# A change to a kernel

A Trainium2 kernel in raw Bass for eight cores. Each change is traced through the code before it is run; then its result is given, and at the end why.

## The inputs

From the reference program:

~~~python
kernel_name = 'mk_seq_postln_d1_jaxref_1024_66a343'
def setup_inputs(seed: int = 0):
    np.random.seed(seed)
    _w = jnp.asarray
    def _L0_attn_setup():
        import jax, jax.numpy as jnp
        import numpy as np
        B, N, D, H, BS = (4, 4096, 1024, 16, 64)
        key = jax.random.key(seed)
        ks = jax.random.split(key, 5)
        s = 0.02
        w = lambda k: jax.random.normal(k, (D, D), dtype=jnp.float32) * s
        return {'x': jax.random.normal(ks[0], (B, N, D), dtype=jnp.float32), 'Wq': w(ks[1]), 'bq': jnp.zeros((D,), jnp.float32), 'Wk': w(ks[2]), 'bk': jnp.zeros((D,), jnp.float32), 'Wv': w(ks[3]), 'bv': jnp.zeros((D,), jnp.float32), 'Wo': w(ks[4]), 'bo': jnp.zeros((D,), jnp.float32), 'global_indices': jnp.array([0, N // BS - 1], dtype=jnp.int32)}
    _L0_attn_in = _L0_attn_setup()
    def _L0_ffn_setup():
        import jax, jax.numpy as jnp
        import numpy as np
        B, S, D, H, E, K = (4, 2048, 1024, 4096, 4, 2)
        key = jax.random.key(seed)
        ks = jax.random.split(key, 7)
        s1 = 1.0 / np.sqrt(D)
        s2 = 1.0 / np.sqrt(H)
        return {'x': jax.random.normal(ks[0], (B, S, D), jnp.float32), 'w1': jax.random.uniform(ks[1], (E, D, H), jnp.float32, -s1, s1), 'b1': jax.random.uniform(ks[2], (E, H), jnp.float32, -s1, s1), 'w2': jax.random.uniform(ks[3], (E, H, D), jnp.float32, -s2, s2), 'b2': jax.random.uniform(ks[4], (E, D), jnp.float32, -s2, s2), 'wr': jax.random.uniform(ks[5], (D, E), jnp.float32, -s1, s1), 'br': jax.random.uniform(ks[6], (E,), jnp.float32, -s1, s1)}
    _L0_ffn_in = _L0_ffn_setup()
    _d = {
        "L0_attn_x": _L0_attn_in["x"],
        "L0_attn_Wq": _L0_attn_in["Wq"],
        "L0_attn_bq": _L0_attn_in["bq"],
        "L0_attn_Wk": _L0_attn_in["Wk"],
        "L0_attn_bk": _L0_attn_in["bk"],
        "L0_attn_Wv": _L0_attn_in["Wv"],
        "L0_attn_bv": _L0_attn_in["bv"],
        "L0_attn_Wo": _L0_attn_in["Wo"],
        "L0_attn_bo": _L0_attn_in["bo"],
        "L0_attn_global_indices": _L0_attn_in["global_indices"],
        "L0_ffn_w1": _L0_ffn_in["w1"],
        "L0_ffn_b1": _L0_ffn_in["b1"],
        "L0_ffn_w2": _L0_ffn_in["w2"],
        "L0_ffn_b2": _L0_ffn_in["b2"],
        "L0_ffn_wr": _L0_ffn_in["wr"],
        "L0_ffn_br": _L0_ffn_in["br"],
    }
    _x0 = _d["L0_attn_x"]
    _d["L0_attn_x"] = jax.random.normal(jax.random.fold_in(jax.random.key(seed), 1), (16, 2048, 1024), dtype=_x0.dtype)
    del _x0
    return _d
~~~

## The kernel

This version passes the check below. Parts that the changes do not touch are left out, as marked.

~~~python
from contextlib import ExitStack
import numpy as np
import concourse.bass as bass
import concourse.mybir as mybir
from concourse.bass_utils import run_bass_kernel_spmd
F32 = mybir.dt.float32
BF16 = mybir.dt.bfloat16
U32 = mybir.dt.uint32
AF = mybir.ActivationFunctionType
ALU = mybir.AluOpType
AX = mybir.AxisListType
N_CORES = 8
B_CORE = 2
SEQ = 2048
D = 1024
# ... lines 16 to 19 left out
E = 4
HID = 4096
TOK = B_CORE * SEQ
NPR = 8
NCH = SEQ // 128
NBLK = TOK // 128
TILE = 512
# ... lines 27 to 29 left out
NQ = [4 if o == "F" else 2 for o in ORDER]
QC = [sum(NQ[:j]) for j in range(NT + 1)]
# ... lines 32 to 45 stand in the diff
    "w1_ld0", "w1_ld1", "w1_ld2", "w1_ld3", "w1_ld4", "w1_ld5", "w1_ld6", "w1_ld7",
    "w2_ld0", "w2_ld1", "w2_ld2", "w2_ld3", "w2_ld4", "w2_ld5", "w2_ld6", "w2_ld7",
# ... lines 48 to 52 left out
def build_program(g_gather, g_keep):
    NK = len(g_keep)
    nc = bass.Bass("TRN2", target_bir_lowering=False)
    def hbm(name, shape, dt, kind="Internal"):
        return nc.dram_tensor(name, shape, dt, kind=kind).ap()
    IN = "ExternalInput"
    x_h = hbm("x", [TOK, D], F32, IN)
    xT_h = hbm("xT", [B_CORE, 4, 128, 8 * 512], F32, IN)
    wqk_h = hbm("wqk", [NPR, 128, 2 * D], F32, IN)
    wv_h = hbm("wv", [128, 8 * D], F32, IN)
    wo_h = hbm("wo", [128, 8 * D], F32, IN)
    bqk_h = hbm("bqk", [128, 16], F32, IN)
# ... lines 65 to 70 stand in the diff
    w2_h = hbm("w2", [8, E * 128, 4096], F32, IN)
    b2_h = hbm("b2", [E, D], F32, IN)
    y_h = hbm("y", [TOK, D], F32, "ExternalOutput")
    w1s = [hbm(f"w1s{k}", [E * 128, 4096], BF16) for k in range(8)]
    w2s = [hbm(f"w2s{k}", [E * 128, 4096], BF16) for k in range(8)]
    xs = hbm("xs", [TOK + TRASH, D], BF16)
    acc = [hbm(f"acc{i}", [TOK + TRASH, 512], F32) for i in range(2)]
    vt = hbm("vt", [VT * TILE, 2], U32)
    vt8 = vt.rearrange("(r q) w -> r (q w)", q=4)
    vt4 = vt.rearrange("(r q) w -> r (q w)", q=2)
    es = ExitStack()
    S = {n: es.enter_context(nc.semaphore(n)) for n in SEMS}
    def sb(es_, name, shape, dtype):
        return es_.enter_context(nc.sbuf_tensor(name, shape, dtype))
    def psum(name, shape, dtype):
        return es.enter_context(nc.psum_tensor(name, shape, dtype))
    ident = sb(es, "ident", [128, 128], BF16)
    ltri = sb(es, "ltri", [128, 128], BF16)
    ones_bf = sb(es, "ones_bf", [128, 128], BF16)
    ones32 = sb(es, "ones32", [128, 128], F32)
    epsc = sb(es, "epsc", [128, 1], F32)
    br_b = sb(es, "br_b", [128, E], F32)
    wts4 = sb(es, "wts4", [128, E], F32)
    ebase = sb(es, "ebase", [128, E], F32)
    k512 = sb(es, "k512", [128, 8], F32)
    iotu = sb(es, "iotu", [128, NT], F32)
    bse = sb(es, "bse", [128, 16], F32)
    iotp = sb(es, "iotp", [128, 1], F32)
# ... lines 99 to 104 stand in the diff
    mcar = sb(es, "mcar", [128, E], F32)
    mcar_bf = sb(es, "mcar_bf", [128, E], BF16)
    rtt = [sb(es, f"rtt{i}", [128, 8 * E], F32) for i in range(6)]
    rts = [sb(es, f"rts{i}", [128, 8], F32) for i in range(8)]
    vidx = sb(es, "vidx", [128, NT], U32)
    widx = sb(es, "widx", [128, NT], U32)
    dum = sb(es, "dum", [1, 1], F32)
    tab = sb(es, "tab", [128, 2 * QC[NT]], U32)
    es_a = ExitStack()
    wv = sb(es_a, "wv_sb", [128, 8 * D], BF16)
# ... lines 115 to 119 left out
    wo = sb(es_a, "wo_sb", [128, 8 * D], BF16)
    ctx = sb(es_a, "ctx", [128, NCH * D], BF16)
# ... lines 122 to 127 left out
    bq8 = sb(es_a, "bq8", [128, 8], F32)
# ... lines 129 to 133 left out
    ctxT = [sb(es_a, f"ctxT{i}", [128, D], BF16) for i in range(2)]
    xr = [sb(es_a, f"xr{i}", [128, D], F32) for i in range(3)]
    xb16 = [sb(es_a, f"xb16_{i}", [128, D], BF16) for i in range(2)]
    junk = sb(es_a, "junk", [128, D], BF16)
    with ExitStack() as e1:
        P = [sb(e1, f"P{i}", [128, 640], BF16) for i in range(3)]
        PT = [sb(e1, f"PT{i}", [128, 640], BF16) for i in range(2)]
# ... lines 141 to 149 stand in the diff
    bo_p = [ctx[:, 4 * D:5 * D], ctx[:, 5 * D:6 * D], ctx[:, 6 * D:7 * D]]
    junkF = junk.bitcast(F32)
    es_f = ExitStack()
# ... lines 153 to 173 left out
    psV = psum("psV", [128, 512], F32)
# ... lines 175 to 180 stand in the diff
        return [q2 for q2 in range(n2) if max(0, 2 * NQ[j] - 1 - n2 + q2) == at]
# ... lines 182 to 185 left out
    POS = {}
    nbank = [0, 0]
    def put(key, bank):
        POS[key] = (bank, nbank[bank])
# ... lines 190 to 243 left out
        return (0, 64) if keep[0] % 2 == 0 else (64, 128)
# ... lines 245 to 250 stand in the diff
        sp.dma_start(vt.rearrange("(t p q) w -> p t (q w)", p=128, q=4),
                     vinit.rearrange("p (t k) -> p t k", k=8)).then_inc(S["init_st"], 16)
        sp.dma_start(xs[TOK:TOK + TRASH, :].rearrange("(q p) d -> p q d", p=128),
                     zrow[:, :].unsqueeze(1).broadcast_to([128, 4, D])).then_inc(S["init_st"], 16)
        for i in range(2):
# ... lines 256 to 291 stand in the diff
                     b1_h.rearrange("(e p) k -> p e k", p=128)).then_inc(S["b1a_ld"], 16)
        for i in range(32):
            e, k = i // 8, i % 8
            if i:
                sp.wait_ge(S["csm"], 8 * i)
            if i == 0:
                sp.wait_ge(S["cast0"], 16 * 16)
            if i == 8:
                sp.wait_ge(S["castr"], 48 * 16)
# ... lines 301 to 316 left out
    def run_gpsimd(gp):
# ... lines 318 to 356 left out
        gp.affine_select(out=ident[:, :], in_=ident[:, :], compare_op=ALU.not_equal, fill=1.0,
                         base=0, pattern=[[-1, 128]], channel_multiplier=1)
        gp.affine_select(out=ltri[:, :], in_=ones_bf[:, :], compare_op=ALU.is_gt, fill=0.0,
                         base=0, pattern=[[1, 128]], channel_multiplier=-1).then_inc(S["const"], 1)
        jobs = [(w, s, k, e) for e in range(E) for k in range(8)
                for w, s in ((w1_h, w1s), (w2_h, w2s))]
        def cast(i):
            src, dst, k, e = jobs[i]
# ... lines 365 to 370 stand in the diff
                n = NPR * b + pr
# ... lines 372 to 374 left out
                if pr == NPR - 1 and b + 1 < B_CORE:
# ... lines 376 to 396 stand in the diff
        def load_rows(j):
# ... lines 398 to 405 left out
        def load_b1(j):
            if j:
                gp.wait_ge(S["h_act"], 32 * (j - 1) + 1)
            gp.indirect_dma_start(b1g[j % 2][:, :], None, b1_h,
                                  bass.IndirectOffsetOnAxis(ap=widx[:, j:j + 1], axis=0)).then_inc(S["b1_ld"], 16)
        def load_w(dst, srcs, sem, k, j):
            gp.indirect_dma_start(dst[:, 4096 * k:4096 * k + 4096], None, srcs[k],
                                  bass.IndirectOffsetOnAxis(ap=widx[:, j:j + 1], axis=0)).then_inc(S[f"{sem}{k}"], 16)
# ... lines 414 to 423 stand in the diff
        gp.wait_ge(S["vt_st"], 16 * 64)
# ... lines 425 to 463 left out
    def run_tensor(pe):
# ... lines 465 to 470 left out
        def kq_half(n, tt, which, half):
# ... lines 472 to 478 left out
            for dc in range(4 * half, 4 * half + 4):
                mm = pe.matmul(psP[bank][:, :], kq_col(n, which, dc),
                               xT[:, 4096 * tt + 512 * dc:4096 * tt + 512 * dc + 512], start=dc == 0, stop=dc == 7)
            if half:
                mm.then_inc(S[f"pp_ps{bank}"], 1)
        def kq_tile(n, tt, which):
            kq_half(n, tt, which, 0)
# ... lines 486 to 491 stand in the diff
                               wv[:, D * dc + 512 * half:D * dc + 512 * half + 512], start=dc == 0, stop=dc == 7)
            mm.then_inc(S[f"pp_ps{bank}"], 1)
        def scores(n, c):
            G = 16 * n + c
            if c == 0:
                bank, m = POS[("k", n, 3)]
                pe.wait_ge(S[f"pp_ev{bank}"], m + 1)
# ... lines 499 to 523 left out
        def turn(n, c):
            G = 16 * n + c
# ... lines 526 to 530 left out
            for u in range(2):
# ... lines 532 to 538 left out
                mm = pe.matmul(psT[:, o + 192:o + 320], p[:, 192:320], ident[:, :], start=True, stop=True,
                               is_transpose=True)
            mm.then_inc(S["t_ps"], 1)
        def values(n, c):
            G = 16 * n + c
            pe.wait_ge(S["pt_ev"], G + 1)
            if G:
                pe.wait_ge(S["nrm"], G)
            if c == 0:
# ... lines 548 to 553 stand in the diff
                o = 130 * u
                cl, ch = (c - 1) % NCH, (c + 1) % NCH
                pe.matmul(psV[:, o:o + 65], t[:, 0:128], vcol(c, h), start=u == 0, stop=False)
                pe.matmul(psV[64:128, o:o + 65], t[0:64, 128:192], vcol(ch, h)[0:64, :], start=False, stop=False)
                pe.matmul(psV[0:64, o:o + 65], t[64:128, 128:192], vcol(cl, h)[64:128, :], start=False, stop=False)
                mm = pe.matmul(psV[:, o + 65:o + 130], t[:, 192:320], vg[:, 65 * h:65 * h + 65], start=False,
                               stop=u == 1)
            mm.then_inc(S["pv_ps"], 1)
# ... lines 562 to 590 left out
        def ctx_turn(k):
# ... lines 592 to 600 left out
            for f in range(8):
                mm = pe.matmul(psT[:, 128 * f:128 * f + 128], ctx[:, D * c + 128 * f:D * c + 128 * f + 128],
                               ident[:, :], start=True, stop=True, is_transpose=True)
            mm.then_inc(S["ct_ps"], 1)
        def out_proj(k):
            c = k % NCH
            pe.wait_ge(S["ct_ev"], k + 1)
# ... lines 608 to 611 left out
            else:
# ... lines 613 to 618 stand in the diff
                    pe.matmul(psS[:, o:o + 512], ctxT[k % 2][:, 128 * dc:128 * dc + 128],
                              wo[:, D * dc + 512 * half:D * dc + 512 * half + 512], start=dc == 0, stop=False)
                pe.matmul(psS[:, o:o + 512], ones_bf[:, :], bo3[:, 512 * half:512 * half + 512], start=False,
                          stop=True).then_inc(S["o_ps"], 1)
        def ranks(g):
            pe.wait_ge(S["rt_m"], g + 1)
# ... lines 625 to 648 stand in the diff
            for n in range(NPR * b, NPR * b + NPR):
# ... lines 650 to 684 left out
            for c in range(NCH):
                k = NCH * b + c
                if b + 1 < B_CORE:
                    v_tile(b + 1, c, 0)
                    v_tile(b + 1, c, 1)
# ... lines 690 to 700 stand in the diff
            if QC[j] + q:
                pe.wait_ge(S["ft_ev"], QC[j] + q)
            else:
                pe.wait_ge(S["ct_ev"], NBLK)
            for dc in range(8):
                mm = pe.matmul(psT[:, 128 * dc:128 * dc + 128], xg[:, D * q + 128 * dc:D * q + 128 * dc + 128],
                               ident[:, :], start=True, stop=True, is_transpose=True)
            mm.then_inc(S["ft_ps"], 1)
# ... lines 709 to 745 left out
        for half in range(2):
# ... lines 747 to 750 left out
    def run_scalar(ac):
        def q_evac(n, tt):
            bank, m = POS[("q", n, tt)]
            ac.wait_ge(S[f"pp_ps{bank}"], m + 1)
            if n == 0 and tt == 0:
                ac.wait_ge(S["bq8"], 1)
            ac.activation(qT[n % 2][:, 512 * tt:512 * tt + 512], psP[bank][:, :], AF.Identity,
                          bias=bq8[:, n % NPR:n % NPR + 1], scale=0.125).then_inc(S[f"pp_ev{bank}"], 1)
        def soft(n, c):
            G = 16 * n + c
# ... lines 761 to 768 stand in the diff
                              bias=nmx[G % 3][:, u:u + 1])
                a = ac.activation(P[G % 3][:, 320 * u + 192:320 * u + 320], psS[:, o + 192:o + 320], AF.Exp,
                                  bias=nmx[G % 3][:, 2 + u:3 + u])
            a.then_inc(S["exp"], 1)
        def turned(n, c):
            G = 16 * n + c
            ac.wait_ge(S["t_ps"], G + 1)
            if G >= 2:
                ac.wait_ge(S["pv_ps"], G - 1)
            ac.activation(PT[G % 2][:, :], psT[:, 0:640], AF.Copy).then_inc(S["pt_ev"], 1)
        def row_soft(n, i, j):
            R = NK * n + i
# ... lines 781 to 794 left out
        for b in range(B_CORE):
# ... lines 796 to 814 left out
            def ctx_turned(k):
                ac.wait_ge(S["ct_ps"], k + 1)
                if k >= 2:
                    ac.wait_ge(S["o_ps"], 2 * (k - 1))
                ac.activation(ctxT[k % 2][:, :], psT[:, :], AF.Copy).then_inc(S["ct_ev"], 1)
            ctx_turned(NCH * b)
            for c in range(NCH):
# ... lines 822 to 846 stand in the diff
            w = 128 * NQ[j]
# ... lines 848 to 851 left out
            for hc in range(32):
# ... lines 853 to 856 left out
                ac.activation(hT[:, TILE * hc:TILE * hc + w], psS[:, 512 * (m % 4):512 * (m % 4) + w], AF.Gelu,
                              bias=b1g[j % 2][:, hc:hc + 1]).then_inc(S["h_act"], 1)
        for half in range(2):
# ... lines 860 to 871 left out
    def run_vector(v):
# ... lines 873 to 908 left out
        def maxes(n, c):
            G = 16 * n + c
# ... lines 911 to 913 left out
            s3 = psS[:, 1024 * (G % 2):1024 * (G % 2) + 1024].rearrange("p (u k) -> p u k", k=512)
            v.reduce_max(nmx[G % 3][:, 0:2], s3[:, :, 0:192], AX.X, negate=True)
            v.reduce_max(nmx[G % 3][:, 2:4], s3[:, :, 192:320], AX.X, negate=True).then_inc(S["mx"], 1)
# ... lines 917 to 924 stand in the diff
            v.reciprocal(rzt[:, :].unsqueeze(2), o4[:, :, 64:65]).then_inc(S["rz"], 1)
            v.wait_ge(S["rz"], G + 1)
            if G >= 2:
                v.wait_ge(S["ctx"], G - 1)
            v.tensor_tensor(ntmp[G % 2][:, :].rearrange("p (k w) -> p k w", w=64), o4[:, :, 0:64],
                            rzt[:, :].unsqueeze(2).broadcast_to([128, 4, 64]), ALU.mult).then_inc(S["nrm"], 1)
            v.wait_ge(S["nrm"], G + 1)
            parts = plain_parts(c)
# ... lines 933 to 942 left out
        def row_max(n, i, j):
            R = NK * n + i
# ... lines 945 to 955 left out
        def row_turned(n, i, half):
            R = NK * n + i
            bank, m = POS[("rt", n, i, half)]
            v.wait_ge(S[f"pp_ps{bank}"], m + 1)
            if R:
                before = (n, i - 1) if i else (n - 1, NK - 1)
                bank2, m2 = POS[("rv", *before)]
                v.wait_ge(S[f"pp_ps{bank2}"], m2 + 1)
            v.tensor_copy(PT_row[:, 1024 * half:1024 * half + 1024], psPb[bank][:, :]).then_inc(S[f"pp_ev{bank}"], 1)
        def row_normal(n, i):
            R, g = NK * n + i, g_keep[i]
            bank, m = POS[("rv", n, i)]
            v.wait_ge(S[f"pp_ps{bank}"], m + 1)
            v.reciprocal(rrzt[:, :], psP[bank][:, 64:65]).then_inc(S["rrz"], 1)
            v.wait_ge(S["rrz"], R + 1)
            for u in range(2):
                o = D * (g // 2) + 128 * (n % NPR) + 64 * u
# ... lines 973 to 1043 stand in the diff
        v.wait_ge(S["cst_ld"], 32)
        v.tensor_scalar(bq8[:, :], bqk[:, 0:8], 0.125, None, ALU.mult).then_inc(S["bq8"], 1)
        for tt in range(4):
            k_evac(0, tt)
# ... lines 1048 to 1053 stand in the diff
            rest = bo_r if i else bo_b
            v.tensor_copy(bo_p[i], rest).then_inc(S["bo_s"], 1)
            v.wait_ge(S["bo_s"], 2 * i + 1)
            v.tensor_copy(bo3[32 * i:32 * i + 1, :], bo_p[i][32 * i:32 * i + 1, :]).then_inc(S["bo3"], 1)
            v.tensor_tensor(bo_r, rest, bo_p[i], ALU.subtract).then_inc(S["bo_s"], 1)
            v.wait_ge(S["bo_s"], 2 * i + 2)
        for c in range(8, NCH):
# ... lines 1061 to 1066 stand in the diff
            for n in range(NPR * b, NPR * b + NPR):
                for c in range(NCH):
                    if c + 2 < NCH:
# ... lines 1070 to 1075 stand in the diff
                        if part[1] == 3:
                            g_copies(part[0])
                    if NK and c == 2:
# ... lines 1079 to 1096 left out
            if b + 1 < B_CORE:
                for tt in range(4):
                    k_evac(NPR, tt)
# ... lines 1100 to 1134 stand in the diff
        ne, ln, cum, dl = rts[0], rts[1], rts[2], rts[3]
        c48 = rtt[0][:, 0:32].rearrange("p (e k) -> p e k", k=8)
        step(v.tensor_copy(ne[:, 0:E], psV[:, 0:E]))
        step(v.tensor_tensor(c48, ne[:, 0:E].unsqueeze(2).broadcast_to([128, E, 8]),
# ... lines 1139 to 1169 left out
        v.tensor_copy(vi3[:, :, 2:3], EJ[:, NFULL:NT].unsqueeze(2)).then_inc(S["idx"], 1)
# ... lines 1171 to 1175 left out
                          psT[:, :].rearrange("p (c t) -> p c t", t=128)).then_inc(S["ft_ev"], 1)
# ... lines 1177 to 1183 stand in the diff
        for q in range(NQ[0]):
# ... lines 1185 to 1257 left out
def kernel(L0_attn_x, L0_attn_Wq, L0_attn_bq, L0_attn_Wk, L0_attn_bk,
# ... lines 1259 to 1265 left out
    def f32(a):
        return np.ascontiguousarray(a, dtype=np.float32)
# ... lines 1268 to 1274 left out
    common = {
        "wqk": f32(wqk.transpose(3, 0, 1, 2, 4).reshape(NPR, 128, 2 * D)),
        "wv": by_part(L0_attn_Wv).reshape(128, 8 * D),
        "wo": by_part(L0_attn_Wo).reshape(128, 8 * D),
        "bqk": f32(np.concatenate([f32(L0_attn_bq).reshape(8, 128).T, f32(L0_attn_bk).reshape(8, 128).T], axis=1)),
# ... lines 1280 to 1285 stand in the diff
        "w2": f32(w2.reshape(8, E * 128, 4096)),
# ... lines 1287 to 1293 left out
        in_maps.append(dict(common, x=f32(shard.reshape(TOK, D)), xT=xT))
# ... lines 1295 to 1298 left out
~~~

## The check

Each version is built for the chip and then run in the instruction-level simulator with its race detector on. The run must end, and the outputs must be finite and agree with the reference within bounds. A version can fail by a data race, a semaphore race, a deadlock, NaN or inf, wrong values, a read of memory that it has not written, or a refusal by the build. The simulator fills memory that was never written with NaN and refuses most reads of bytes that still belong to an earlier tile. The race detector takes semaphore waits and drains, with what follows from them, as order. Queue order serves between TensorE's matmuls and transposes, except in the row-tile case below; on another engine it does not order a compute instruction's write after an earlier compute instruction's read, whatever the distance. It also counts as data races, when nothing orders them, two engines on one PSUM bank and 32-partition quadrant, reads included; two matmuls from different row tiles of one tiling mode into one bank and quadrant; and two Pool instructions in which different Q7 cores both read or both write the same 16 partitions, the cores being counted from each operand's start partition. A wait on an engine's compute instruction covers its earlier compute instructions. Most reads of SBUF or PSUM bytes last written under another tensor's name are refused, padding included.

## Change 1, to the kernel above

~~~diff
--- before.py
+++ after.py
@@ -32,14 +32,17 @@
 CS_HC = (1, 3, 4, 6, 7)
 CAP = TOK
 VT = 40
+GROUPS = ((0, 8), (8, 8), (16, 8), (24, 6), (30, 2))
+XLD = [(kind, NCH * b + c) for b in range(B_CORE) for kind in "wo" for c in range(NCH)]
+XIDX = {key: i for i, key in enumerate(XLD)}
 TRASH = 512
 SEMS = (
     "const", "vi", "cst_ld", "bo_ld", "bvb_ld", "wv_ld", "wo_ld", "wqk_ld0", "wqk_ld1",
-    "xt_ld0", "xt_ld1", "xt_ld2", "xt_ld3", "bq8", "init_st", "wrb_ld",
+    "xt_ld0", "xt_ld1", "xt_ld2", "xt_ld3", "bq8", "init_st", "wrb_ld", "rp_ld", "won_ld", "sm3", "wo_ps", "wow", "xws", "lg_ps", "lg_rd",
     "pp_ps0", "pp_ps1", "pp_ev0", "pp_ev1", "vg_cp", "g_cp", "gq_cp",
     "s_ps", "mx", "exp", "t_ps", "pt_ev", "pv_ps", "rz", "nrm", "ctx",
     "rmx", "rrz",
-    "ct_ps", "ct_ev", "o_ps", "r_add", "bst", "agg", "lnv", "rstd", "nmr", "x1", "lgt",
+    "ct_ps", "ct_ev", "o_ps", "r_add", "bst", "agg", "lnv", "rstd", "nmr", "x1",
     "xr_ld0", "xr_ld1", "xr_ld2", "bo_s", "bo3", "cvt", "acc_st0", "acc_st1", "acc_st2", "xs_st0", "xs_st1",
     "rt", "rt_m", "rt_d", "rt_e", "rk_ps", "rt_i", "mc", "vt_st", "cn_ps", "idx", "cz",
     "cast0", "castr",
@@ -65,6 +68,9 @@
     bv_h = hbm("bv", [D], F32, IN)
     bo_h = hbm("bo", [D], F32, IN)
     wr_h = hbm("wr", [E * D], F32, IN)
+    wrp_h = hbm("wrp", [128, 8 * E], F32, IN)
+    won_h = hbm("won", [128, 8 * D], F32, IN)
+    bop_h = hbm("bop", [128, 8], F32, IN)
     br_h = hbm("br", [E], F32, IN)
     w1_h = hbm("w1", [8, E * 128, 4096], F32, IN)
     b1_h = hbm("b1", [E * 128, 32], F32, IN)
@@ -99,6 +105,10 @@
     stat = [sb(es, f"stat{i}", [128, 12], F32) for i in range(2)]
     mv = [sb(es, f"mv{i}", [128, 4], F32) for i in range(2)]
     lgr = sb(es, "lgr", [128, NBLK * E], F32)
+    xw = sb(es, "xw", [128, NBLK * E], F32)
+    mva = sb(es, "mva", [128, NBLK * 4], F32)
+    wow = sb(es, "wow", [128, 8 * 3 * E], BF16)
+    wb = sb(es, "wb", [128, 2 * E], F32)
     dd = sb(es, "dd", [128, NBLK * 4], U32)
     slot = sb(es, "slot", [128, NBLK * 2], U32)
     msel = sb(es, "msel", [128, 8 * E], BF16)
@@ -141,9 +151,16 @@
         P_row = sb(e1, "P_row", [128, SEQ], BF16)
         PT_row = sb(e1, "PT_row", [128, SEQ], BF16)
         ntmp = [sb(e1, f"ntmp{i}", [128, 256], F32) for i in range(2)]
-    with ExitStack() as e2:
-        wr_b = sb(e2, "wr_b", [128, E * D], F32)
     es_a.close()
+    wr_b = wv.bitcast(F32)
+    won = ctx[:, 8 * D:16 * D]
+    wrp = ctx.bitcast(F32)[:, 3584:3584 + 32]
+    bop = ctx.bitcast(F32)[:, 3616:3624]
+    sm = ctx.bitcast(F32)[:, 3624:3664]
+    smr = ctx.bitcast(F32)[:, 3664:3704]
+    sm3 = ctx[:, 7424:7544]
+    wof = ctx.bitcast(F32)[:, 3800:3832]
+    wor = ctx.bitcast(F32)[:, 3840:3872]
     vinit = junk.bitcast(U32)[:, 0:VT * 8]
     zrow = xb16[0]
     bo_b, bo_r = ctx.bitcast(F32)[:, 0:D], ctx.bitcast(F32)[:, D:2 * D]
@@ -175,6 +192,11 @@
     gateF = tab.bitcast(F32)
     ddF = dd.bitcast(F32)
     NPAIRS = NPR * B_CORE
+    RANKS_AT = {}
+    for g, (k0, nb) in enumerate(GROUPS):
+        RANKS_AT.setdefault(min(k0 + nb + 1, k0 - k0 % NCH + NCH - 1), []).append(g)
+    def n_acc(i):
+        return sum(1 for j in range(i % 3, i + 1, 3) if XLD[j][0] == "o")
     def next_rows(j, hf, q):
         n2 = NQ[j + 1] if j + 1 < NT else 0
         at = NQ[j] * hf + q
@@ -245,6 +267,8 @@
     def run_sync(sp):
         sp.dma_start(bqk[:, :], bqk_h).then_inc(S["cst_ld"], 16)
         sp.dma_start(br_b[:, :], br_h.partition_broadcast(128)).then_inc(S["cst_ld"], 16)
+        sp.dma_start(wrp, wrp_h).then_inc(S["rp_ld"], 16)
+        sp.dma_start(bop, bop_h).then_inc(S["rp_ld"], 16)
         sp.wait_ge(S["xt_ld3"], 16)
         sp.dma_start(bo_b, bo_h.partition_broadcast(128)).then_inc(S["bo_ld"], 16)
         sp.wait_ge(S["vi"], 2)
@@ -256,36 +280,39 @@
             sp.dma_start(acc[i][TOK:TOK + TRASH, :].rearrange("(q p) d -> p q d", p=128),
                          zrow.bitcast(F32)[:, 0:512].unsqueeze(1).broadcast_to([128, 4, 512])
                          ).then_inc(S["init_st"], 16)
-        def load_x(k):
-            if k >= 3:
-                sp.wait_ge(S[f"acc_st{k % 3}"], 32 * (k // 3))
-                sp.wait_ge(S["lgt"], E * (k - 2))
-            sp.dma_start(xr[k % 3][:, :], x_h[128 * k:128 * k + 128, :]).then_inc(S[f"xr_ld{k % 3}"], 16)
-        for k in range(3):
-            load_x(k)
+        def load_x(i):
+            if i >= 3:
+                kind, k = XLD[i - 3]
+                if kind == "w":
+                    sp.wait_ge(S["xws"], E * (k + 1))
+                else:
+                    sp.wait_ge(S[f"acc_st{i % 3}"], 32 * n_acc(i - 3))
+            k = XLD[i][1]
+            sp.dma_start(xr[i % 3][:, :], x_h[128 * k:128 * k + 128, :]).then_inc(S[f"xr_ld{i % 3}"], 16)
+        for i in range(3):
+            load_x(i)
         for b in range(B_CORE):
-            sp.wait_ge(S["pv_ps"], 128 * (b + 1))
-            sp.wait_ge(S["nrm"], 128 * (b + 1))
-            sp.wait_ge(S["ctx"], 128 * (b + 1))
-            if NK:
-                bank, m = POS[("rv", NPR * b + NPR - 1, NK - 1)]
-                sp.wait_ge(S[f"pp_ev{bank}"], m + 1)
+            for half in range(2):
+                bank, m = POS[("v", b, NCH - 1, half)]
+                sp.wait_ge(S[f"pp_ps{bank}"], m + 1)
             sp.dma_start(wr_b[:, :], wr_h.partition_broadcast(128)).then_inc(S["wrb_ld"], 16)
             for c in range(NCH):
+                load_x(XIDX["w", NCH * b + c] + 3)
+            for c in range(NCH):
                 k = NCH * b + c
+                i = XIDX["o", k]
                 sp.wait_ge(S["x1"], k + 1)
-                for i in range(2):
-                    sp.dma_start(acc[i][128 * k:128 * k + 128, :],
-                                 xr[k % 3][:, 512 * i:512 * i + 512]).then_inc(S[f"acc_st{k % 3}"], 16)
+                for h in range(2):
+                    sp.dma_start(acc[h][128 * k:128 * k + 128, :],
+                                 xr[i % 3][:, 512 * h:512 * h + 512]).then_inc(S[f"acc_st{i % 3}"], 16)
                 sp.wait_ge(S["cvt"], k + 1)
                 sp.dma_start(xs[128 * k:128 * k + 128, :], xb16[k % 2][:, :]).then_inc(S[f"xs_st{k % 2}"], 16)
-                if k + 3 < NBLK:
-                    load_x(k + 3)
+                if i + 3 < len(XLD):
+                    load_x(i + 3)
         sp.wait_ge(S["o_ps"], 2 * NBLK)
         sp.wait_ge(S["ct_ev"], NBLK)
-        sp.wait_ge(S["lgt"], E * NBLK)
         for i in range(3):
-            sp.wait_ge(S[f"acc_st{i}"], 32 * len(range(i, NBLK, 3)))
+            sp.wait_ge(S[f"acc_st{i}"], 32 * n_acc(len(XLD) - 3 + (i - len(XLD)) % 3))
         for i in range(2):
             sp.wait_ge(S[f"xs_st{i}"], 16 * 16)
         sp.dma_start(b1a[:, :].rearrange("p (e k) -> p e k", k=32),
@@ -365,6 +392,7 @@
             gp.dma_start(dst[k][128 * e:128 * e + 128, :],
                          src[k][128 * e:128 * e + 128, :]).then_inc(S["cast0" if e == 0 else "castr"], 16)
         load_wqk(1)
+        gp.dma_start(won, won_h).then_inc(S["won_ld"], 16)
         gp.dma_start(wo[:, :], wo_h).then_inc(S["wo_ld"], 16)
         for b in range(B_CORE):
             for pr in range(NPR):
@@ -376,21 +404,17 @@
                     bank, m = POS[("q", n, 3)]
                     gp.wait_ge(S[f"pp_ps{bank}"], m + 1)
                     load_xT(b + 1)
+                    gp.wait_ge(S["xws"], E * NCH * (b + 1))
+                    gp.dma_start(wv[:, :], wv_h).then_inc(S["wv_ld"], 16)
                 for i in range(4):
                     cast(4 * n + i)
-            for i in range(16):
-                if i == 0:
-                    gp.wait_ge(S["rt_i"], 2 * b + 1)
+            for g, (k0, nb) in enumerate(GROUPS):
+                if k0 // NCH == b:
+                    gp.wait_ge(S["rt_i"], g + 1)
                     gp.wait_ge(S["init_st"], 64)
-                j = 16 * 2 * b + i
-                gp.indirect_dma_start(vt, bass.IndirectOffsetOnAxis(ap=slot[:, j:j + 1], axis=0),
-                                      dd[:, 2 * j:2 * j + 2], None).then_inc(S["vt_st"], 16)
-            for i in range(16):
-                if i == 0:
-                    gp.wait_ge(S["rt_i"], 2 * b + 2)
-                j = 16 * (2 * b + 1) + i
-                gp.indirect_dma_start(vt, bass.IndirectOffsetOnAxis(ap=slot[:, j:j + 1], axis=0),
-                                      dd[:, 2 * j:2 * j + 2], None).then_inc(S["vt_st"], 16)
+                    for j in range(2 * k0, 2 * (k0 + nb)):
+                        gp.indirect_dma_start(vt, bass.IndirectOffsetOnAxis(ap=slot[:, j:j + 1], axis=0),
+                                              dd[:, 2 * j:2 * j + 2], None).then_inc(S["vt_st"], 16)
         def load_tab(j):
             gp.indirect_dma_start(tab[:, 2 * QC[j]:2 * QC[j + 1]], None, vt8 if NQ[j] == 4 else vt4,
                                   bass.IndirectOffsetOnAxis(ap=vidx[:, j:j + 1], axis=0)).then_inc(S["tab_ld"], 16)
@@ -414,10 +438,9 @@
         gp.wait_ge(S["idx"], 1)
         gp.wait_ge(S["cast0"], 16 * 16)
         gp.wait_ge(S["castr"], 48 * 16)
-        gp.wait_ge(S["lgt"], E * NBLK)
         gp.wait_ge(S["o_ps"], 2 * NBLK)
         for i in range(3):
-            gp.wait_ge(S[f"acc_st{i}"], 32 * len(range(i, NBLK, 3)))
+            gp.wait_ge(S[f"acc_st{i}"], 32 * n_acc(len(XLD) - 3 + (i - len(XLD)) % 3))
         for i in range(2):
             gp.wait_ge(S[f"xs_st{i}"], 16 * 16)
         load_w(w1sb, w1s, "w1_ld", 0, 0)
@@ -486,6 +509,8 @@
             kq_half(n, tt, which, 1)
         def v_tile(b, c, half):
             bank = claim(("v", b, c, half))
+            if c == 0 and half == 0:
+                pe.wait_ge(S["wv_ld"], 16 * (b + 1))
             for dc in range(8):
                 o = 4096 * (c // 4) + 512 * dc + 128 * (c % 4)
                 mm = pe.matmul(psP[bank][:, :], xT[:, o:o + 128],
@@ -548,6 +573,7 @@
                 pe.wait_ge(S["vg_cp"], n // NPR + 1)
                 if n == NPR:
                     pe.wait_ge(S["rt_i"], 2)
+                    pe.wait_ge(S["lg_rd"], NCH)
             for u in range(2):
                 h = 2 * (n % NPR) + u
                 t = PT[G % 2][:, 320 * u:320 * u + 320]
@@ -613,6 +639,15 @@
                 pe.wait_ge(S["r_add"], 2 * (k - 1))
             if k == 0:
                 pe.wait_ge(S["bo3"], 3)
+                pe.wait_ge(S["wow"], 1)
+            if k:
+                pe.wait_ge(S["lg_rd"], k)
+            for g in RANKS_AT.get(k - 1, ()):
+                pe.wait_ge(S["rt_i"], g + 1)
+            for dc in range(8):
+                mm = pe.matmul(psV[:, 288:300], ctxT[k % 2][:, 128 * dc:128 * dc + 128],
+                               wow[:, 12 * dc:12 * dc + 12], start=dc == 0, stop=dc == 7)
+            mm.then_inc(S["lg_ps"], 1)
             for half in range(2):
                 o = 1024 * (c % 2) + 512 * half
                 for dc in range(8):
@@ -625,24 +660,31 @@
             if g:
                 pe.wait_ge(S["mc"], g)
                 pe.wait_ge(S["rt_i"], g)
-            pe.wait_ge(S["nrm"], 128 * (g // 2 + 1))
-            r3 = psV[:, 0:32].rearrange("p (b e) -> p b e", e=E)
-            m3 = msel[:, :].rearrange("p (b e) -> p b e", e=E)
-            pe.matmul(psV[:, 0:32], ltri[:, :], msel[:, :], start=True, stop=False)
-            for i in range(8):
+            k0, nb = GROUPS[g]
+            pe.wait_ge(S["nrm"], 128 * (k0 // NCH + 1))
+            pe.wait_ge(S["lg_rd"], min(k0 + nb + 2, k0 - k0 % NCH + NCH))
+            pe.matmul(psV[:, 0:4 * nb], ltri[:, :], msel[:, 0:4 * nb], start=True, stop=False)
+            for i in range(nb):
                 pe.matmul(psV[:, 4 * i:4 * i + 4], ones_bf[:, :], mcar_bf[:, :], start=False, stop=False)
-            for i in range(7):
-                for i2 in range(i + 1, 8):
+            for i in range(nb - 1):
+                for i2 in range(i + 1, nb):
                     mm = pe.matmul(psV[:, 4 * i2:4 * i2 + 4], ones_bf[:, :], msel[:, 4 * i:4 * i + 4],
-                                   start=False, stop=i == 6)
+                                   start=False, stop=i == nb - 2)
             mm.then_inc(S["rk_ps"], 1)
         for tt in range(4):
             kq_tile(0, tt, 0)
             kq_tile(0, tt, 1)
-        pe.wait_ge(S["wv_ld"], 16)
         for c in range(NCH):
             v_tile(0, c, 0)
             v_tile(0, c, 1)
+        pe.wait_ge(S["won_ld"], 16)
+        pe.wait_ge(S["sm3"], 1)
+        for ic in range(8):
+            for oc in range(8):
+                pe.matmul(psV[:, 320 + 12 * ic:332 + 12 * ic], won[:, D * oc + 128 * ic:D * oc + 128 * ic + 128],
+                          sm3.rearrange("p (s k) -> p s k", k=40)[:, :, 4 * oc:4 * oc + 4], start=oc == 0, stop=oc == 7)
+        pe.matmul(psV[:, 416:440], ones_bf[:, :], sm3.rearrange("p (s k) -> p s k", k=40)[:, :, 32:40],
+                  start=True, stop=True).then_inc(S["wo_ps"], 1)
         for b in range(B_CORE):
             scores(NPR * b, 0)
             scores(NPR * b, 1)
@@ -690,11 +732,10 @@
                 if c + 1 < NCH:
                     ctx_turn(k + 1)
                 out_proj(k)
-                if c == 10:
-                    ranks(2 * b)
-            ranks(2 * b + 1)
-        pe.wait_ge(S["mc"], 4)
-        pe.wait_ge(S["rt_i"], 4)
+                for g in RANKS_AT.get(k, ()):
+                    ranks(g)
+        pe.wait_ge(S["mc"], len(GROUPS))
+        pe.wait_ge(S["rt_i"], len(GROUPS))
         pe.matmul(psV[:, 0:E], ones_bf[:, :], mcar_bf[:, :], start=True, stop=True).then_inc(S["cn_ps"], 1)
         def rows_turn(j, q):
             pe.wait_ge(S["xg_ld"], 16 * QC[j + 1])
@@ -761,8 +802,6 @@
             ac.wait_ge(S["mx"], G + 1)
             if G >= 3:
                 ac.wait_ge(S["t_ps"], G - 2)
-            if c == 0 and n == NPR:
-                ac.wait_ge(S["lgt"], E * NCH)
             for u in range(2):
                 o = 1024 * (G % 2) + 512 * u
                 ac.activation(P[G % 3][:, 320 * u:320 * u + 192], psS[:, o:o + 192], AF.Exp,
@@ -822,25 +861,24 @@
                 k = NCH * b + c
                 if c + 1 < NCH:
                     ctx_turned(k + 1)
-                i = k % 2
+                t = xr[XIDX["o", k] % 3]
+                m = 4 * k
                 ac.wait_ge(S["agg"], k + 1)
-                ac.activation(mv[i][:, 2:3], mv[i][:, 1:2], AF.Ln, bias=epsc[:, :]).then_inc(S["lnv"], 1)
+                ac.activation(mva[:, m + 2:m + 3], mva[:, m + 1:m + 2], AF.Ln, bias=epsc[:, :]).then_inc(S["lnv"], 1)
                 ac.wait_ge(S["lnv"], k + 1)
-                ac.activation(mv[i][:, 2:3], mv[i][:, 2:3], AF.Exp, scale=-0.5).then_inc(S["rstd"], 1)
+                ac.activation(mva[:, m + 2:m + 3], mva[:, m + 2:m + 3], AF.Exp, scale=-0.5).then_inc(S["rstd"], 1)
                 ac.wait_ge(S["nmr"], k + 1)
                 if k >= 2:
                     ac.wait_ge(S[f"xs_st{k % 2}"], 16 * (k // 2))
                 elif k == 0:
                     ac.wait_ge(S["init_st"], 64)
-                ac.activation(xb16[k % 2][:, :], xr[k % 3][:, :], AF.Identity, bias=mv[i][:, 3:4],
-                              scale=mv[i][:, 2:3]).then_inc(S["cvt"], 1)
-                ac.activation(xr[k % 3][:, :], xr[k % 3][:, :], AF.Identity, bias=mv[i][:, 3:4],
-                              scale=mv[i][:, 2:3]).then_inc(S["x1"], 1)
-                if c == 8:
-                    ac.wait_ge(S["rt_d"], 2 * b + 1)
-                    ac.activation(rts[5][:, :], rts[4][:, :], AF.Exp).then_inc(S["rt_e"], 1)
-            ac.wait_ge(S["rt_d"], 2 * b + 2)
-            ac.activation(rts[5][:, :], rts[4][:, :], AF.Exp).then_inc(S["rt_e"], 1)
+                ac.activation(xb16[k % 2][:, :], t[:, :], AF.Identity, bias=mva[:, m + 3:m + 4],
+                              scale=mva[:, m + 2:m + 3]).then_inc(S["cvt"], 1)
+                ac.activation(t[:, :], t[:, :], AF.Identity, bias=mva[:, m + 3:m + 4],
+                              scale=mva[:, m + 2:m + 3]).then_inc(S["x1"], 1)
+                for g in RANKS_AT.get(k, ()):
+                    ac.wait_ge(S["rt_d"], g + 1)
+                    ac.activation(rts[5][:, 0:GROUPS[g][1]], rts[4][:, 0:GROUPS[g][1]], AF.Exp).then_inc(S["rt_e"], 1)
         ac.wait_ge(S["b1a_ld"], 16)
         ac.activation(gb1a[:, :], b1a[:, :], AF.Gelu).then_inc(S["gb1a"], 1)
         for j in range(NT):
@@ -917,8 +955,6 @@
         def normal(n, c):
             G = 16 * n + c
             v.wait_ge(S["pv_ps"], G + 1)
-            if c == 0 and n == NPR:
-                v.wait_ge(S["lgt"], E * NCH)
             o4 = psV[:, 0:260].rearrange("p (k w) -> p k w", w=65)
             if G:
                 v.wait_ge(S["nrm"], G)
@@ -973,71 +1009,108 @@
                 cp = v.tensor_scalar(ctx[64 * (g % 2):64 * (g % 2) + 64, o:o + 64],
                                      psP[bank][64 * u:64 * u + 64, 0:64], rrzt[64 * u:64 * u + 64, :], None, ALU.mult)
             cp.then_inc(S[f"pp_ev{bank}"], 1)
-        def logits(k):
-            v.wait_ge(S["x1"], k + 1)
-            if k % NCH == 0:
-                v.wait_ge(S["wrb_ld"], 16 * (k // NCH + 1))
-            if k == 0:
+        def x_router(b, m):
+            k, e = NCH * b + m // E, m % E
+            i = XIDX["w", k]
+            v.wait_ge(S[f"xr_ld{i % 3}"], 16 * (i // 3 + 1))
+            if m == 0:
+                v.wait_ge(S["wrb_ld"], 16 * (b + 1))
+            if k == 0 and e == 0:
                 v.wait_ge(S["init_st"], 64)
-            for e in range(E):
-                if e or k:
-                    v.wait_ge(S["lgt"], E * k + e)
-                v.scalar_tensor_tensor(junk[:, :], xr[k % 3][:, :], 1.0, wr_b[:, D * e:D * e + D], ALU.mult,
-                                       ALU.mult, accum_out=lgr[:, E * k + e:E * k + e + 1]).then_inc(S["lgt"], 1)
+            else:
+                v.wait_ge(S["xws"], E * k + e)
+            v.scalar_tensor_tensor(junk[:, :], xr[i % 3][:, :], 1.0, wr_b[:, D * e:D * e + D], ALU.mult,
+                                   ALU.mult, accum_out=xw[:, E * k + e:E * k + e + 1]).then_inc(S["xws"], 1)
+        def in_three(parts, x, rest):
+            for i in range(3):
+                step(v.tensor_copy(parts[i], rest if i else x))
+                if i < 2:
+                    step(v.tensor_tensor(rest, rest if i else x, parts[i], ALU.subtract))
+        def router_small():
+            v.wait_ge(S["rp_ld"], 32)
+            step(v.tensor_copy(sm[:, 0:32], wrp))
+            w3 = wrp.rearrange("p (c e) -> p e c", e=E)
+            step(v.reduce_sum(sm[:, 32:36], w3, AX.X))
+            b3 = smr[:, 0:32].rearrange("p (e c) -> p e c", c=8)
+            step(v.tensor_tensor(b3, w3, bop.unsqueeze(1).broadcast_to([128, E, 8]), ALU.mult))
+            step(v.reduce_sum(sm[:, 36:40], b3, AX.X))
+            in_three([sm3[:, 40 * i:40 * i + 40] for i in range(3)], sm, smr)
+            v.memset(dum[:, :], 0.0).then_inc(S["sm3"], 1)
+        def router_out():
+            v.wait_ge(S["wo_ps"], 1)
+            step(v.reduce_sum(wof.rearrange("p (c e) -> p c e", e=E),
+                              psV[:, 320:416].rearrange("p (c s e) -> p c e s", s=3, e=E), AX.X))
+            step(v.reduce_sum(wb[:, :], psV[:, 416:440].rearrange("p (s k) -> p k s", s=3), AX.X))
+            w4 = wow[:, :].rearrange("p (c s e) -> p s c e", s=3, e=E)
+            in_three([w4[:, i] for i in range(3)], wof.rearrange("p (c e) -> p c e", e=E),
+                     wor.rearrange("p (c e) -> p c e", e=E))
+            v.memset(dum[:, :], 0.0).then_inc(S["wow"], 1)
         def step(op):
             nonlocal n_rt
             op.then_inc(S["rt"], 1)
             n_rt += 1
             v.wait_ge(S["rt"], n_rt)
-        def b84(t):
-            return t[:, :].rearrange("p (b e) -> p b e", e=E)
-        def wide(t):
-            return t[:, :].unsqueeze(2).broadcast_to([128, 8, E])
-        def each(t):
-            return t[:, :].unsqueeze(1).broadcast_to([128, 8, E])
         def choose(g):
+            k0, nb = GROUPS[g]
             if g:
                 v.wait_ge(S["rk_ps"], g)
                 v.wait_ge(S["rt_i"], g)
                 v.wait_ge(S["rt_e"], g)
-            v.wait_ge(S["lgt"], 8 * E * (g + 1))
+            v.wait_ge(S["lg_rd"], k0 + nb)
+            v.wait_ge(S["rstd"], k0 + nb)
+            def be(t):
+                return t[:, 0:E * nb].rearrange("p (b e) -> p b e", e=E)
+            def wide(t):
+                return t[:, 0:nb].unsqueeze(2).broadcast_to([128, nb, E])
+            def each(t):
+                return t[:, 0:E].unsqueeze(1).broadcast_to([128, nb, E])
             L, eq, sel1, L2, sel2, _ = rtt
             m1, mx, m2, mx2, df, e2, r1, g2 = rts
-            lg = lgr[:, 32 * g:32 * g + 32].rearrange("p (b e) -> p b e", e=E)
-            step(v.tensor_tensor(b84(L), lg, each(br_b), ALU.add))
-            step(v.reduce_max(m1[:, :], b84(L), AX.X))
-            step(v.tensor_tensor(b84(eq), b84(L), wide(m1), ALU.is_ge))
-            step(v.tensor_tensor(b84(eq), b84(eq), each(wts4), ALU.mult))
-            step(v.reduce_max(mx[:, :], b84(eq), AX.X))
-            step(v.tensor_tensor(b84(sel1), b84(eq), wide(mx), ALU.is_ge))
-            step(v.scalar_tensor_tensor(L2[:, :], sel1[:, :], -1e30, L[:, :], ALU.mult, ALU.add))
-            step(v.reduce_max(m2[:, :], b84(L2), AX.X))
-            step(v.tensor_tensor(b84(eq), b84(L2), wide(m2), ALU.is_ge))
-            step(v.tensor_tensor(b84(eq), b84(eq), each(wts4), ALU.mult))
-            step(v.reduce_max(mx2[:, :], b84(eq), AX.X))
-            step(v.tensor_tensor(b84(sel2), b84(eq), wide(mx2), ALU.is_ge))
-            v.tensor_tensor(msel[:, :], sel1[:, :], sel2[:, :], ALU.add).then_inc(S["rt_m"], 1)
-            v.tensor_tensor(df[:, :], m2[:, :], m1[:, :], ALU.subtract).then_inc(S["rt_d"], 1)
+            m4 = mva[:, 4 * k0:4 * (k0 + nb)].rearrange("p (b w) -> p b w", w=4)
+            q = slice(E * k0, E * (k0 + nb))
+            step(v.tensor_tensor(L[:, 0:E * nb], lgr[:, q], xw[:, q], ALU.add))
+            step(v.tensor_tensor(be(L), be(L), each(wb[:, E:2 * E]), ALU.add))
+            step(v.tensor_tensor(be(L2), m4[:, :, 0:1].broadcast_to([128, nb, E]), each(wb), ALU.mult))
+            step(v.tensor_tensor(be(L), be(L), be(L2), ALU.subtract))
+            step(v.tensor_tensor(be(L), be(L), m4[:, :, 2:3].broadcast_to([128, nb, E]), ALU.mult))
+            step(v.tensor_tensor(be(L), be(L), each(br_b), ALU.add))
+            step(v.reduce_max(m1[:, 0:nb], be(L), AX.X))
+            step(v.tensor_tensor(be(eq), be(L), wide(m1), ALU.is_ge))
+            step(v.tensor_tensor(be(eq), be(eq), each(wts4), ALU.mult))
+            step(v.reduce_max(mx[:, 0:nb], be(eq), AX.X))
+            step(v.tensor_tensor(be(sel1), be(eq), wide(mx), ALU.is_ge))
+            step(v.scalar_tensor_tensor(L2[:, 0:E * nb], sel1[:, 0:E * nb], -1e30, L[:, 0:E * nb], ALU.mult, ALU.add))
+            step(v.reduce_max(m2[:, 0:nb], be(L2), AX.X))
+            step(v.tensor_tensor(be(eq), be(L2), wide(m2), ALU.is_ge))
+            step(v.tensor_tensor(be(eq), be(eq), each(wts4), ALU.mult))
+            step(v.reduce_max(mx2[:, 0:nb], be(eq), AX.X))
+            step(v.tensor_tensor(be(sel2), be(eq), wide(mx2), ALU.is_ge))
+            v.tensor_tensor(msel[:, 0:E * nb], sel1[:, 0:E * nb], sel2[:, 0:E * nb], ALU.add).then_inc(S["rt_m"], 1)
+            v.tensor_tensor(df[:, 0:nb], m2[:, 0:nb], m1[:, 0:nb], ALU.subtract).then_inc(S["rt_d"], 1)
         def place(g):
+            k0, nb = GROUPS[g]
+            def be(t):
+                return t[:, 0:E * nb].rearrange("p (b e) -> p b e", e=E)
             L, eq, sel1, L2, sel2, vs = rtt
             m1, mx, m2, mx2, df, e2, r1, g2 = rts
             v.wait_ge(S["rt_e"], g + 1)
-            step(v.tensor_scalar(r1[:, :], e2[:, :], 1.0, None, ALU.add))
-            step(v.reciprocal(r1[:, :], r1[:, :]))
-            step(v.tensor_tensor(g2[:, :], e2[:, :], r1[:, :], ALU.mult))
-            d4 = ddF[:, 32 * g:32 * g + 32].rearrange("p (b k w) -> p b k w", k=2, w=2)
-            v.tensor_copy(d4[:, :, 0, 1], r1[:, :])
-            step(v.tensor_copy(d4[:, :, 1, 1], g2[:, :]))
+            step(v.tensor_scalar(r1[:, 0:nb], e2[:, 0:nb], 1.0, None, ALU.add))
+            step(v.reciprocal(r1[:, 0:nb], r1[:, 0:nb]))
+            step(v.tensor_tensor(g2[:, 0:nb], e2[:, 0:nb], r1[:, 0:nb], ALU.mult))
+            d4 = ddF[:, 4 * k0:4 * (k0 + nb)].rearrange("p (b k w) -> p b k w", k=2, w=2)
+            v.tensor_copy(d4[:, :, 0, 1], r1[:, 0:nb])
+            step(v.tensor_copy(d4[:, :, 1, 1], g2[:, 0:nb]))
             v.wait_ge(S["rk_ps"], g + 1)
-            step(v.tensor_tensor(b84(vs), psV[:, 0:32].rearrange("p (b e) -> p b e", e=E), each(ebase), ALU.add))
-            step(v.tensor_tensor(L[:, :], sel1[:, :], vs[:, :], ALU.mult))
-            step(v.reduce_sum(m1[:, :], b84(L), AX.X))
-            step(v.tensor_tensor(L[:, :], sel2[:, :], vs[:, :], ALU.mult))
-            step(v.reduce_sum(m2[:, :], b84(L), AX.X))
-            s3 = slot[:, 16 * g:16 * g + 16].rearrange("p (b k) -> p b k", k=2)
-            v.tensor_copy(s3[:, :, 0], m1[:, :])
-            v.tensor_copy(s3[:, :, 1], m2[:, :]).then_inc(S["rt_i"], 1)
-            step(v.reduce_sum(mx[:, 0:E], msel[:, :].rearrange("p (b e) -> p e b", e=E), AX.X))
+            step(v.tensor_tensor(be(vs), psV[:, 0:E * nb].rearrange("p (b e) -> p b e", e=E),
+                                 ebase[:, :].unsqueeze(1).broadcast_to([128, nb, E]), ALU.add))
+            step(v.tensor_tensor(L[:, 0:E * nb], sel1[:, 0:E * nb], vs[:, 0:E * nb], ALU.mult))
+            step(v.reduce_sum(m1[:, 0:nb], be(L), AX.X))
+            step(v.tensor_tensor(L[:, 0:E * nb], sel2[:, 0:E * nb], vs[:, 0:E * nb], ALU.mult))
+            step(v.reduce_sum(m2[:, 0:nb], be(L), AX.X))
+            s3 = slot[:, 2 * k0:2 * (k0 + nb)].rearrange("p (b k) -> p b k", k=2)
+            v.tensor_copy(s3[:, :, 0], m1[:, 0:nb])
+            v.tensor_copy(s3[:, :, 1], m2[:, 0:nb]).then_inc(S["rt_i"], 1)
+            step(v.reduce_sum(mx[:, 0:E], msel[:, 0:E * nb].rearrange("p (b e) -> p e b", e=E), AX.X))
             step(v.tensor_tensor(mcar[:, :], mcar[:, :], mx[:, 0:E], ALU.add))
             v.tensor_copy(mcar_bf[:, :], mcar[:, :]).then_inc(S["mc"], 1)
             v.wait_ge(S["mc"], g + 1)
@@ -1048,6 +1121,7 @@
         v.wait_ge(S["bvb_ld"], 16)
         for c in range(8):
             v_evac(0, c)
+        router_small()
         v.wait_ge(S["const"], 1)
         v.wait_ge(S["bo_ld"], 16)
         for i in range(3):
@@ -1061,6 +1135,7 @@
             v_evac(0, c)
         g_copies(0)
         vg_copies(0)
+        router_out()
         for b in range(B_CORE):
             maxes(NPR * b, 0)
             maxes(NPR * b, 1)
@@ -1070,6 +1145,9 @@
                         maxes(n, c + 2)
                     elif kq_in_pair(n):
                         maxes(n + 1, c + 2 - NCH)
+                    for m in range(E * NCH):
+                        if 7 * m // 4 == 16 * (n % NPR) + c:
+                            x_router(b, m)
                     part = kq_part(n, c)
                     if part and part[2] == 0 and part[3] == 1:
                         k_evac(part[0], part[1])
@@ -1100,35 +1178,36 @@
                 g_copies(NPR)
             for c in range(NCH):
                 k = NCH * b + c
-                i = k % 2
+                i, x = k % 2, XIDX["o", k]
                 if b + 1 < B_CORE:
                     v_evac(b + 1, c)
-                v.wait_ge(S[f"xr_ld{k % 3}"], 16 * (k // 3 + 1))
+                if c:
+                    for g in RANKS_AT.get(k - 1, ()):
+                        place(g)
+                v.wait_ge(S["lg_ps"], k + 1)
+                v.reduce_sum(lgr[:, E * k:E * k + E], psV[:, 288:300].rearrange(
+                    "p (s e) -> p e s", e=E), AX.X).then_inc(S["lg_rd"], 1)
+                v.wait_ge(S[f"xr_ld{x % 3}"], 16 * (x // 3 + 1))
                 for half in range(2):
                     v.wait_ge(S["o_ps"], 2 * k + half + 1)
                     o = 1024 * (c % 2) + 512 * half
-                    t = xr[k % 3][:, 512 * half:512 * half + 512]
+                    t = xr[x % 3][:, 512 * half:512 * half + 512]
                     v.tensor_tensor(t, psS[:, o:o + 512], t, ALU.add).then_inc(S["r_add"], 1)
                     v.wait_ge(S["r_add"], 2 * k + half + 1)
                     if k >= 2 and half == 0:
                         v.wait_ge(S["agg"], k - 1)
-                        v.wait_ge(S["x1"], k - 1)
                     v.bn_stats(stat[i][:, 6 * half:6 * half + 6], t).then_inc(S["bst"], 1)
                 v.wait_ge(S["bst"], 2 * k + 2)
-                v.bn_aggr(mv[i][:, 0:2], stat[i][:, :]).then_inc(S["agg"], 1)
-                if c:
-                    logits(k - 1)
+                v.bn_aggr(mva[:, 4 * k:4 * k + 2], stat[i][:, :]).then_inc(S["agg"], 1)
                 v.wait_ge(S["rstd"], k + 1)
                 v.wait_ge(S["agg"], k + 1)
-                v.scalar_tensor_tensor(mv[i][:, 3:4], mv[i][:, 0:1], -1.0, mv[i][:, 2:3], ALU.mult,
-                                       ALU.mult).then_inc(S["nmr"], 1)
-                if c == 8:
-                    choose(2 * b)
-                if c == 12:
-                    place(2 * b)
-            logits(NCH * b + NCH - 1)
-            choose(2 * b + 1)
-            place(2 * b + 1)
+                v.scalar_tensor_tensor(mva[:, 4 * k + 3:4 * k + 4], mva[:, 4 * k:4 * k + 1], -1.0,
+                                       mva[:, 4 * k + 2:4 * k + 3], ALU.mult, ALU.mult).then_inc(S["nmr"], 1)
+                for g, (k0, nb) in enumerate(GROUPS):
+                    if k == k0 + nb - 1:
+                        choose(g)
+            for g in RANKS_AT[NCH * b + NCH - 1]:
+                place(g)
             if b + 1 < B_CORE:
                 vg_copies(b + 1)
         v.wait_ge(S["cn_ps"], 1)
@@ -1177,7 +1256,7 @@
         n_cs = 0
         v.wait_ge(S["o_ps"], 2 * NBLK)
         for i in range(3):
-            v.wait_ge(S[f"acc_st{i}"], 32 * len(range(i, NBLK, 3)))
+            v.wait_ge(S[f"acc_st{i}"], 32 * n_acc(len(XLD) - 3 + (i - len(XLD)) % 3))
         for i in range(2):
             v.wait_ge(S[f"xs_st{i}"], 16 * 16)
         v.memset(cacc[:, :], 0.0).then_inc(S["cz"], 1)
@@ -1280,6 +1359,9 @@
         "bv": f32(L0_attn_bv),
         "bo": f32(L0_attn_bo),
         "wr": f32(f32(L0_ffn_wr).T.reshape(E * D)),
+        "wrp": f32(f32(L0_ffn_wr).reshape(8, 128, E).transpose(1, 0, 2).reshape(128, 8 * E)),
+        "won": f32(f32(L0_attn_Wo).reshape(8, 128, D).transpose(1, 0, 2).reshape(128, 8 * D)),
+        "bop": f32(f32(L0_attn_bo).reshape(8, 128).T),
         "br": f32(L0_ffn_br),
         "w1": f32(w1.reshape(8, E * 128, 4096)),
         "b1": f32(f32(L0_ffn_b1).reshape(E, 32, 128).transpose(0, 2, 1).reshape(E * 128, 32)),
~~~

### Trace

1. The diff, hunk by hunk.
   - Constants: `GROUPS`, `XLD`, `XIDX`; semaphores `rp_ld won_ld sm3 wo_ps wow xws lg_ps lg_rd` arrive and `lgt` goes.
   - HBM inputs `wrp`, `won`, `bop`. New SBUF `xw`, `mva`, `wow`, `wb`.
   - `wr_b` becomes a view of `wv`; `won`, `wrp`, `bop`, `sm`, `smr`, `sm3`, `wof`, `wor` are views of `ctx`.
   - `RANKS_AT` and `n_acc`.
   - Sync: loads of `wrp` and `bop`, each x block loaded twice (kinds "w" and "o"), `wr_b` gated on the last V tiles.
   - Pool: `won` load, second `wv` load, scatters per group.
   - TensorE: Wo·wr product into psV 320:440, logits into psV 288:300, `ranks` with group sizes.
   - ScalarE: `mva` for `mv`, exps at `RANKS_AT`.
   - VectorE: `x_router`, `router_small`, `router_out`, new `choose` and `place` with new call sites.
   - End waits use `n_acc`; host arrays are added.

2. Do the `ctx` views overlap? In fp32 columns: `bo_b` and `bo_r` take 0–2047, `bo_p` (bf16 4096–7167) 2048–3583, `wrp` 3584–3615, `bop` 3616–3623, `sm` 3624–3663, `smr` 3664–3703, `sm3` (bf16 7424–7543) 3712–3771, `wof` 3800–3831, `wor` 3840–3871, `won` from 4096. All are disjoint. VectorE passes `v.wait_ge(S["wo_ps"], 1)` in `router_out` before its attention loop, so its printed attention writes to `ctx` follow TensorE's reads of `won` and `sm3`.

3. Are `wv` and `wr_b` kept apart? 8·1024 bf16 equal 4·1024 fp32, so the size fits. Sync waits for `pp_ps` of V tile (b,15) in both halves before `wr_b` is loaded. Pool waits `xws >= 64` before reloading `wv`. `v_tile(1,0,0)` waits `wv_ld >= 32`. The cycle is closed by waits in both batches.

4. x slots. `XLD` holds w0–w15 at 0–15, o0–o15 at 16–31, w16–w31 at 32–47, o16–o31 at 48–63. Load 3 waits `xws >= 4`, load 16 waits for w13 (`xws >= 56`), load 19 waits for the two stores of index 16, and `cvt` is waited on before it. In batch 1 the last `load_x` is 63, from i=60. `x_router` hits turn 7m//4: m=0 gives 0, m=63 gives 110, below 128, and no two values coincide. The slots close.

5. psV, one bank. The router product is summed by VectorE in `router_out`. Could `values(0,0)` write meanwhile, since `vg_copies(0)` precedes `router_out`? It also waits `pt_ev >= 1`, which comes from `turned` on `t_ps`. The transposed P needs `soft`, which waits `mx`, and `maxes(0,0)` is issued after `router_out`. The wait lines of `turn` are left out, but `pt_ev` itself is printed. In the output phase, `out_proj(k)` waits `lg_rd >= k`, and `ranks(0)` waits min(10,16)=10. `out_proj(10)` waits `rt_i >= 1`, after `place(0)` has read psV. Batch 1 waits `rt_i >= 2` and `lg_rd >= 16`. The Trainium skill says a `first_mm` clears the bits of the bank, not the data; each group here finishes before the next one starts, so no partial sum is lost.

6. Values. The logit is rstd·(x·wr + ctx·W' + bo·wr − mean·Σwr) + br, and `choose` forms exactly that from `xw`, `lgr`, `wb[4:8]`, `wb[0:4]` and `mva`. The twelve columns run (s,e) in both products and the reductions take s. `by_part` is left out, so the orientation of `won` against `wo` cannot be confirmed here.

7. `RANKS_AT` by hand, with NCH=16:
   - g0 (0,8): min(9,15)=9.
   - g1 (8,8): min(17,15)=15.
   - g2 (16,8): min(25,31)=25.
   - g3 (24,6): min(31,31)=31.
   - g4 (30,2): min(33,31)=31.
   So `RANKS_AT[31]` is [3, 4].

8. When does VectorE run `choose` and `place`? `choose(g)` runs at the end of block k0+nb−1: k=7, 15, 23, 29, 31. `place(g)` runs at the start of block k when `RANKS_AT.get(k - 1, ())` names it, or after the loop through `RANKS_AT[NCH * b + NCH - 1]`.
   - g0 is placed at k=10, after `choose(0)` at 7 and before `choose(1)` at 15.
   - g1 is placed after batch 0, before `choose(2)` at 23.
   - g2 is placed at k=26, before `choose(3)` at 29.
   - g3 would need k−1=31 inside the loop, but k ends at 31. It is placed after the loop.
   - `choose(4)` runs inside the loop at k=31.

9. Can `choose(4)` proceed? It opens with `v.wait_ge(S["rk_ps"], g)`, `v.wait_ge(S["rt_i"], g)` and `v.wait_ge(S["rt_e"], g)` with g=4. The increment of `rt_i` is the last slot copy in `place`, one per call. By k=31 places 0, 1 and 2 have run, so `rt_i` is 3. The fourth increment comes from `place(3)`, which stands later on the same VectorE queue. Nothing ahead of the wait can supply it.

10. Could another engine raise `rt_i`? The printed use elsewhere is as waits only: Pool `rt_i >= g + 1`, TensorE before psV writes, and the end wait for `len(GROUPS)`=5, which agrees with five calls of one increment each. The other waits of `choose(4)` are met: TensorE runs `ranks(3)` after `out_proj(31)` (`rt_m` 4, `mc` 3, `rt_i` 3, `lg_rd` 32 all available), giving `rk_ps` 4, and ScalarE sees `rt_d` 4 and raises `rt_e` to 4. Then TensorE's `ranks(4)` waits `rt_m >= 5`, ScalarE waits `rt_d >= 5`, and Pool waits `rt_i >= 4`. All of these depend on VectorE, which is stuck.

11. Does the run get that far? The earlier groups pass, as in step 8: `place(0)` at k=10 finds `rk_ps` 1 because `ranks(0)` after `out_proj(9)` needs only `lg_rd` 10, which VectorE raised in block 9. `ranks(1)` needs `lg_rd` 16, raised in block 15 before `choose(1)` and `place(1)`. `place(2)` at k=26 follows `ranks(2)` after `out_proj(25)`, with `lg_rd` 26. No circular wait occurs before block 31.

12. Remaining places. `dum` is written by VectorE memsets, and its other users are left out. In `x_router`, `junk` is rewritten only after an `xws` wait, the first time after `init_st`. `mva` has four columns per block, so dropping the old `x1` wait before `bn_stats` leaves no reuse hazard. `n_acc` at the end gives 32 stores' worth split over three slots, matching the stores issued.

13. Weighing: the one certain fault, on every schedule, is the wait in `choose(4)` for `rt_i >= 4` ahead of `place(3)` on the same queue. The unseen orientation and the users of `dum` are only possibilities. The forecast is a hang in the last block of batch 1, with VectorE waiting on itself.

Verdict before the run: it deadlocks (chance of passing: 2 in 100).

### Result

The version deadlocked.

~~~text
DeadlockException: Deadlock detected!
simulate(): machine quiescent with 5 timeline(s) still parked — deadlock:
  Core 0: DVE waits for an instruction of its own.
  Core 0: DVE is stuck at I-36725 (EventSemaphore, just after kernel.py:1204): rt_i (Sem168) is 3 and must be >= 4. DVE I-36787 (TensorCopy, kernel.py:1112) would add 1, but comes 62 instructions after this wait, on the same engine; 1 more instruction would add to it.
  Core 0: PL is stuck at I-845 (EventSemaphore, just before kernel.py:416): rt_i (Sem168) is 3 and must be >= 4. DVE I-36787 (TensorCopy, kernel.py:1112) would add 1, but comes 62 instructions after I-36725, where DVE is stuck; 1 more instruction would add to it.
  Core 0: SP is stuck at I-358 (EventSemaphore, just before kernel.py:328): csm (Sem211) is 0 and must be >= 8. DVE I-36992 (TensorScalarPtr, kernel.py:1285) would add 1, but comes 267 instructions after I-36725, where DVE is stuck; 255 more instructions would add to it.
  Core 0: PE is stuck at I-14719 (EventSemaphore, just after kernel.py:671): rt_m (Sem164) is 4 and must be >= 5. DVE I-36763 (TensorTensor, kernel.py:1088) would add 1, but comes 38 instructions after I-36725, where DVE is stuck.
  Core 0: ACT is stuck at I-30092 (EventSemaphore, just before kernel.py:881): rt_d (Sem165) is 4 and must be >= 5. DVE I-36764 (TensorTensor, kernel.py:1089) would add 1, but comes 39 instructions after I-36725, where DVE is stuck.
~~~

## Trying a fix

Step 9 found this fault: DVE's stuck wait is `rt_i >= 4` in `choose(4)`, and the TensorCopy 62 instructions later is the increment in `place(3)`. The PL, PE and ACT waits follow from it. `place(3)` must precede `choose(4)`, after `ranks(3)`.

~~~diff
--- before.py
+++ after.py
@@ -1205,7 +1205,9 @@
                                        mva[:, 4 * k + 2:4 * k + 3], ALU.mult, ALU.mult).then_inc(S["nmr"], 1)
                 for g, (k0, nb) in enumerate(GROUPS):
-                    if k == k0 + nb - 1:
+                    if k == k0 + nb - 1 and g - 1 not in RANKS_AT[NCH * b + NCH - 1]:
                         choose(g)
             for g in RANKS_AT[NCH * b + NCH - 1]:
+                if g - 1 in RANKS_AT[NCH * b + NCH - 1]:
+                    choose(g)
                 place(g)
             if b + 1 < B_CORE:
~~~

VectorE now ends batch 1 with place(3), choose(4), place(4). TensorE's ranks(3) and ScalarE's fourth exp need only choose(3), so place(3) can proceed; choose(4) then feeds the fifth of each. Groups 0 to 3 keep their places and every count still totals five. The remaining risk is a race or wrong values that the deadlock hid, for instance in the new router product, whose host orientation is partly left out. Chance of passing: 85 in 100.

The patched version passed the check.

The run confirms that the order place(3), choose(4), place(4) ends the deadlock and that no race or wrong value was hidden behind it; the patched version was not run on a chip. It cures the fault. `choose(4)` leaves the block loop, and `place(3)` stays after the loop, now ahead of it. The forecast's "need only `choose(3)`" is false: `ranks(3)` also waits for `lg_rd` 32, `mc` 3 and `rt_i` 3, all supplied earlier.

## Why change 1 failed

The rule comes from the code and the message: a wait cannot be met by an increment later in its own queue. A chip would hang too; the Trainium skill's page on debugging hangs names unsatisfiable semaphore waits as a cause.

Before the change, fixed positions protected these lines: `choose(2 * b)` at c == 8, `place(2 * b)` at c == 12, and the second pair after the block loop, so each group was placed before the next was chosen.

The trace in hindsight. The forecast was right, for the cause the message gives. Steps 7 to 9 decided it, and step 10's values for TensorE, ScalarE and Pool match the parked waits.

Two slips do not change the verdict. Step 11 says that `ranks(0)` needs only `lg_rd` 10; it also waits for `rt_m` 1 and `nrm` 128, both supplied earlier. Step 12 says `n_acc` "gives 32 stores' worth". It counts 32 blocks of two stores each, 64 stores; the factor of 32 in the wait is right.

The doubts over the orientation of `won` in step 6, and over users of `dum` in step 12, rest on left-out lines. The failing run does not reach a value comparison; the patched version keeps both and agreed with the reference.

To carry over. When work is split into unequal groups whose start and finish sit at computed loop positions on one in-order queue, tabulate both positions for every group. Check that each finish precedes the next start that waits on it, the short last group above all.
